# Spectral heat diffusion with an adjacency matrix, residual add and LayerNorm

A Trainium2 kernel in raw Bass, and a series of changes to it. Each change is traced through the code, then its result is given.

The kernel walks 64 groups of four 128 by 512 adjacency tiles. Tensor sums x transposed times adjacency into `y_ps` over eight groups per column block; Scalar copies that sum, Tensor transposes it, Vector scales it by exp(-evals·t), and Scalar and Vector split the result into `s_hi` and `s_lo`. Nine groups later (`LAG`) a second product multiplies s with transposed tiles into `o_ps`, and Vector adds it to `acc`; even groups are transposed by Tensor into `at_ps`, odd ones are reloaded and turned by Vector into `turned`. Every operand is split into a float32r high and low part and multiplied in three matmuls, with Vector or Pool making the low parts. Counting semaphores per tile order the engines, three `Fori` turns of 16 steps form the middle, and the last steps normalise the rows.

## The reference

~~~python
import numpy as np
import jax
import jax.numpy as jnp
def _softmax(x, axis=-1):
    return jax.nn.softmax(x, axis=axis)
def _gelu(x):
    return jax.nn.gelu(x, approximate=True)
def _silu(x):
    return jax.nn.silu(x)
def _sigmoid(x):
    return jax.nn.sigmoid(x)
def _layernorm(x, axis=-1, eps=1e-05):
    m = jnp.mean(x, axis=axis, keepdims=True)
    v = jnp.var(x, axis=axis, keepdims=True)
    return (x - m) / jnp.sqrt(v + eps)
def _scatter_add(tgt, idx, src, axis=0):
    return tgt.at[idx].add(src)
def _segment_sum(src, seg, n):
    return jax.ops.segment_sum(src, seg, n)
kernel_name = 'mk_adj_resnorm_d1_adj_r2_a5696c'
def setup_inputs(seed: int=0):
    np.random.seed(seed)
    _w = jnp.asarray
    def _rec_inputs():
        import jax
        import jax.numpy as jnp
        _gk = jax.random.key(seed)
        x = -0.0005207 + 1.001 * jax.random.normal(jax.random.fold_in(_gk, 1), (4096, 128), jnp.float32)
        _a = jax.random.bernoulli(jax.random.fold_in(_gk, 2), 0.000488281, (4096, 4096))
        _a = jnp.logical_or(_a, jnp.swapaxes(_a, -1, -2))
        _a = jnp.logical_or(_a, jnp.eye(4096, dtype=bool))
        _af = _a.astype(jnp.float32)
        _af = _af * jax.random.uniform(jax.random.fold_in(_gk, 3), (4096, 4096), jnp.float32, 0.05, 5.41998)
        adj = _af
        return (x, adj)
    x, adj = _rec_inputs()
    def _L0_gnn_setup():
        import jax, jax.numpy as jnp
        import numpy as np
        N = 4096
        C = 128
        key = jax.random.key(seed)
        k1, k2, k3 = jax.random.split(key, 3)
        x = jax.random.normal(k1, (N, C), dtype=jnp.float32)
        evals = jax.random.uniform(k2, (N,), dtype=jnp.float32)
        evecs = jax.random.normal(k3, (N, N), dtype=jnp.float32)
        t = jnp.ones((1,), dtype=jnp.float32)
        return {'x': x, 'evals': evals, 'evecs': evecs, 't': t}
    _L0_gnn_all = _L0_gnn_setup()
    _L0_gnn_in = {k: v for k, v in _L0_gnn_all.items() if k in ('evals', 't')}
    del _L0_gnn_all
    return {'x': x, 'adj': adj, 'L0_gnn_evals': _L0_gnn_in['evals'], 'L0_gnn_t': _L0_gnn_in['t']}
def reference(x, adj, L0_gnn_evals, L0_gnn_t):
    import jax
    import jax.numpy as jnp
    def _L0_gnn_ref(x, evals, evecs, t):
        import jax, jax.numpy as jnp
        import numpy as np
        N = 4096
        C = 128
        t_eff = jnp.clip(t[0], 1e-08, None)
        x_spec = jnp.einsum('nk,nc->kc', evecs, x)
        coefs = jnp.exp(-evals * t_eff)[:, None]
        out = jnp.einsum('nk,kc->nc', evecs, coefs * x_spec)
        return out
    x = _layernorm(x + _L0_gnn_ref(x, L0_gnn_evals, adj, L0_gnn_t), axis=-1)
    return x
_drawn_inputs = setup_inputs
def setup_inputs(seed=0):
    import zlib
    import numpy as np
    out = dict(_drawn_inputs(seed))
    spreads = {}
    factors = {}
    for name, (base, spread) in spreads.items():
        noise = np.random.default_rng([zlib.crc32(name.encode()), seed]).standard_normal(out[name].shape)
        drawn = base * np.exp(spread * noise) if base else spread * noise
        out[name] = jnp.asarray(drawn.astype(out[name].dtype))
    for name, factor in factors.items():
        out[name] = (out[name] * factor).astype(out[name].dtype)
    return out
~~~

## The kernel

This version passes the check below.

~~~python
from contextlib import ExitStack
import concourse.bass as bass
from concourse import mybir
F32 = mybir.dt.float32
F32R = mybir.dt.float32r
ALU = mybir.AluOpType
ACT = mybir.ActivationFunctionType
P = 128
Q = 32
W = 512
U = W // P
BUFFERS = 4
KEPT = 8
PASSING = 2
TURN = 16
EPS = 1e-5
T_MIN = 1e-8
def heat_layernorm(nc: bass.Bass, x: bass.AP, adj: bass.AP, evals: bass.AP, t: bass.AP, out: bass.AP):
    N, C = x.shape
    G = N // W
    B = N // W
    GROUPS = B * G
    TILES = GROUPS * U
    LAG = G + 1
    KT = N // P
    TURNS = (GROUPS - LAG) // TURN
    TT = TURN * U
    LEAD = LAG * U
    TAIL = TILES - LEAD
    assert C == P and N % W == 0 and TURN == 2 * G == 2 * KEPT and B % 2 == 0 and LAG % 2 == 1
    def rows(a, g):
        if g % 2 == 0:
            return a.rearrange("(g p u) c -> g p u c", p=P, u=U)[g]
        return a.rearrange("(g u p) c -> g p u c", p=P, u=U)[g]
    adj_by_quadrant = adj.rearrange("(g m r) k -> g r m k", r=Q, m=W // Q)
    with ExitStack() as ctx:
        def sb(name, shape, dt=F32):
            return ctx.enter_context(nc.sbuf_tensor(name, shape, dt))
        def sem(name):
            return ctx.enter_context(nc.semaphore(name))
        kept = sb("kept", [P, KEPT, U, W])
        passing = sb("passing", [P, PASSING, U, W])
        again = sb("again", [P, PASSING, W // Q, P])
        turned = sb("turned", [P, U, W])
        x_hi = sb("x_hi", [P, G, U, C], F32R)
        x_lo = sb("x_lo", [P, G, U, C], F32R)
        acc = sb("acc", [P, G, W])
        a_hi = sb("a_hi", [P, BUFFERS, W], F32R)
        a_lo = sb("a_lo", [P, BUFFERS, W], F32R)
        at_hi = sb("at_hi", [P, BUFFERS, W], F32R)
        at_lo = sb("at_lo", [P, BUFFERS, W], F32R)
        y_sb = sb("y_sb", [P, 2, W])
        s_hi = sb("s_hi", [P, 2, 2, U, C], F32R)
        s_lo = sb("s_lo", [P, 2, 2, U, C], F32R)
        ident = sb("ident", [P, P])
        evals_sb = sb("evals_sb", [KT, 2, P])
        t_sb = sb("t_sb", [KT, 1])
        neg_t = sb("neg_t", [KT, 1])
        coef_rows = sb("coef_rows", [KT, 2, P])
        coef = sb("coef", [P, 2, KT])
        eps_sb = sb("eps_sb", [P, 1])
        stats = sb("stats", [P, U, 6])
        mean_var = sb("mean_var", [P, 2, U, 2])
        std = sb("std", [P, 2, U])
        rstd = sb("rstd", [P, 2, U])
        shift = sb("shift", [P, 2, U])
        y_ps = ctx.enter_context(nc.psum_tensor("y_ps", [P, 2, W], F32))
        o_ps = ctx.enter_context(nc.psum_tensor("o_ps", [P, 2, W], F32))
        at_ps = ctx.enter_context(nc.psum_tensor("at_ps", [P, U, W], F32))
        x_loaded = [sem(f"x_loaded{g}") for g in range(G)]
        kept_loaded = [sem(f"kept_loaded{k}") for k in range(KEPT)]
        passing_loaded = [sem(f"passing_loaded{k}") for k in range(PASSING)]
        again_loaded = [sem(f"again_loaded{k}") for k in range(PASSING)]
        spectrum_loaded = sem("spectrum_loaded")
        out_stored = sem("out_stored")
        ident_zeroed = sem("ident_zeroed")
        ident_ready = sem("ident_ready")
        t_ready = sem("t_ready")
        eps_ready = sem("eps_ready")
        coef_rows_ready = sem("coef_rows_ready")
        coef_transposed = sem("coef_transposed")
        coef_ready = sem("coef_ready")
        x_hi_ready = sem("x_hi_ready")
        x_lo_ready = sem("x_lo_ready")
        x_transposed = sem("x_transposed")
        a_hi_ready = sem("a_hi_ready")
        a_lo_ready_dve = sem("a_lo_ready_dve")
        a_lo_ready_pool = sem("a_lo_ready_pool")
        first_done = sem("first_done")
        at_transposed = sem("at_transposed")
        at_turned = sem("at_turned")
        at_hi_ready = sem("at_hi_ready")
        at_lo_ready_dve = sem("at_lo_ready_dve")
        at_lo_ready_pool = sem("at_lo_ready_pool")
        second_done = sem("second_done")
        acc_written = sem("acc_written")
        y_copied = sem("y_copied")
        y_transposed = sem("y_transposed")
        s_scaled = sem("s_scaled")
        s_hi_ready = sem("s_hi_ready")
        s_ready = sem("s_ready")
        rows_transposed = sem("rows_transposed")
        stats_ready = sem("stats_ready")
        mean_var_ready = sem("mean_var_ready")
        std_ready = sem("std_ready")
        rstd_ready = sem("rstd_ready")
        shift_ready = sem("shift_ready")
        rows_ready = sem("rows_ready")
        def adj_tile(n):
            i = n // U
            return kept[:, i // 2 % KEPT, n % U] if i % 2 == 0 else passing[:, i // 2 % PASSING, n % U]
        def own(m):
            return m // U // 2 * U + m % U + 1
        def odd(m):
            return m // U % 2 == 1
        def on_pool(m):
            return m >= TAIL and odd(m)
        def pool_count(m):
            return sum(on_pool(k) for k in range(TAIL, m + 1))
        def finished(i):
            return i - LAG - 1 - (GROUPS - G)
        def s_made(i):
            return [(i // G - 1, i % G)] if i % G < 2 and G <= i <= GROUPS + 1 else []
        out_rows = [kept[:, 0:2].rearrange("p k u w -> p (k u) w")[:, g] for g in range(G)]
        block = ctx.enter_context(nc.Block())
        @block.sync
        def _(sp):
            def load_kept(i, turn=0):
                sp.dma_start(kept[:, i // 2 % KEPT], rows(adj, i % G)[:, :, bass.ts(turn * 2 + i // G, W)]
                             ).then_inc(kept_loaded[i // 2 % KEPT], 16)
            def load_passing(i, turn=0):
                sp.dma_start(passing[:, i // 2 % PASSING], rows(adj, i % G)[:, :, bass.ts(turn * 2 + i // G, W)]
                             ).then_inc(passing_loaded[i // 2 % PASSING], 16)
            def load_again(j, turn=0):
                for b in range(U):
                    columns = bass.ds(turn * (2 * W) + (j // G * W + b * P), P)
                    sp.dma_start(again[b * Q:(b + 1) * Q, j // 2 % PASSING], adj_by_quadrant[j % G, :, :, columns]
                                 ).then_inc(again_loaded[j // 2 % PASSING], 16)
            def step(i, turn=0):
                j = i - LAG
                if i % 2 == 1:
                    if 0 <= j and i + 7 < GROUPS:
                        sp.wait_ge(at_transposed, turn * (TT // 2) + own(j * U + U - 1))
                        load_kept(i + 7, turn)
                    if i + 4 < GROUPS:
                        sp.wait_ge(first_done, turn * TT + (i + 1) * U)
                        load_passing(i + 4, turn)
                elif 0 <= j and j + 4 < GROUPS:
                    sp.wait_ge(at_turned, turn * (TT // 2) + own(j * U + U - 1))
                    load_again(j + 4, turn)
            for i in range(LAG + 6):
                if i < G:
                    sp.dma_start(acc[:, i].rearrange("p (u c) -> p u c", u=U), rows(x, i)).then_inc(x_loaded[i], 16)
                if i % 2 == 0:
                    load_kept(i)
                elif i < 4:
                    load_passing(i)
                elif i <= LAG + 2:
                    step(i - 4)
                if i == LAG + 1:
                    load_again(1)
                if i == LAG + 3:
                    load_again(3)
            with sp.Fori(0, TURNS) as turn:
                for i in range(LAG, LAG + TURN):
                    step(i, turn)
            for i in range(LAG + TURNS * TURN, GROUPS + LAG):
                step(i)
            for g in range(G):
                sp.wait_ge(rows_ready, U * (g + 1))
                sp.dma_start(rows(out, g), out_rows[g].rearrange("p (u c) -> p u c", u=U)).then_inc(out_stored, 16)
            sp.wait_ge(out_stored, 16 * G)
        @block.gpsimd
        def _(pool):
            pool.memset(ident[:], 0.0).then_inc(ident_zeroed, 1)
            pool.wait_ge(ident_zeroed, 1)
            pool.affine_select(out=ident[:], in_=ident[:], compare_op=ALU.not_equal, fill=1.0, base=0,
                               pattern=[[-1, P]], channel_multiplier=1).then_inc(ident_ready, 1)
            def split_low(n, turn=0):
                pool.wait_ge(a_hi_ready, turn * TT + (n + 1))
                pool.tensor_tensor(a_lo[:, n % BUFFERS], adj_tile(n), a_hi[:, n % BUFFERS].bitcast(F32),
                                   ALU.subtract).then_inc(a_lo_ready_pool, 1)
            with pool.Fori(0, TURNS) as turn:
                for n in range(LEAD, LEAD + TT):
                    split_low(n, turn)
            for n in range(LEAD + TURNS * TT, TILES):
                split_low(n)
            for m in range(TAIL, TILES):
                if on_pool(m):
                    pool.wait_ge(at_hi_ready, m + 1)
                    pool.tensor_tensor(at_lo[:, m % BUFFERS], turned[:, m % U], at_hi[:, m % BUFFERS].bitcast(F32),
                                       ALU.subtract).then_inc(at_lo_ready_pool, 1)
        @block.scalar
        def _(act):
            act.dma_start(evals_sb[:, 0], evals.rearrange("(k p) -> k p", p=P)).then_inc(spectrum_loaded, 16)
            for b in range(B):
                act.dma_start(evals_sb[b * U:(b + 1) * U, 1].rearrange("k (b c) -> k b c", c=Q),
                              evals[b * W:(b + 1) * W].rearrange("(b k c) -> k b c", k=U, c=Q)
                              ).then_inc(spectrum_loaded, 16)
            act.dma_start(t_sb[:], t.rearrange("(a b) -> a b", a=1).to_broadcast([KT, 1])).then_inc(spectrum_loaded, 16)
            def split_high(n, turn=0):
                i = n // U
                if n % U == 0 and i % 2 == 0:
                    act.wait_ge(kept_loaded[i // 2 % KEPT], turn * 16 + 16 * (i // 2 // KEPT + 1))
                if n % U == 0 and i % 2 == 1:
                    act.wait_ge(passing_loaded[i // 2 % PASSING],
                                turn * (16 * TURN // 2 // PASSING) + 16 * (i // 2 // PASSING + 1))
                if n >= BUFFERS:
                    act.wait_ge(first_done, turn * TT + (n + 1 - BUFFERS))
                act.activation(a_hi[:, n % BUFFERS], adj_tile(n), ACT.Copy).then_inc(a_hi_ready, 1)
            def split_high_transposed(m, turn=0):
                if odd(m):
                    act.wait_ge(at_turned, turn * (TT // 2) + own(m))
                    act.wait_ge(second_done, turn * TT + (m + 1 - BUFFERS))
                    source = turned[:, m % U]
                else:
                    act.wait_ge(at_transposed, turn * (TT // 2) + own(m))
                    source = at_ps[:, m % U]
                act.activation(at_hi[:, m % BUFFERS], source, ACT.Copy).then_inc(at_hi_ready, 1)
            def copy_y(b, turn=0):
                act.wait_ge(first_done, turn * TT + G * U * (b + 1))
                if b >= 1:
                    act.wait_ge(s_ready, turn * 4 + 2 * b)
                act.activation(y_sb[:, 0], y_ps[:, b % 2], ACT.Copy).then_inc(y_copied, 1)
                act.activation(y_sb[:, 1].rearrange("p (k b c) -> p k b c", k=U, c=Q),
                               y_ps[:, b % 2].rearrange("p (b k c) -> p k b c", k=U, c=Q), ACT.Copy).then_inc(y_copied, 1)
            def split_s_high(b, order, turn=0):
                act.wait_ge(s_scaled, turn * 4 + (2 * b + order + 1))
                if b >= 2:
                    act.wait_ge(second_done, turn * TT + G * U * (b - 1))
                act.activation(s_hi[:, b % 2, order], y_sb[:, order].rearrange("p (u c) -> p u c", u=U), ACT.Copy).then_inc(s_hi_ready, 1)
            def deviation(g):
                act.wait_ge(mean_var_ready, g + 1)
                if g >= 2:
                    act.wait_ge(rstd_ready, g - 1)
                act.activation(std[:, g % 2], mean_var[:, g % 2, :, 1], ACT.Sqrt, bias=eps_sb[:]).then_inc(std_ready, 1)
            def normalise(g):
                act.wait_ge(shift_ready, g + 1)
                for u in range(U):
                    act.activation(out_rows[g][:, u * C:(u + 1) * C], y_ps[:, g % 2, u * C:(u + 1) * C], ACT.Identity,
                                   scale=rstd[:, g % 2, u:u + 1], bias=shift[:, g % 2, u:u + 1]).then_inc(rows_ready, 1)
            def step(i, turn=0):
                j = i - LAG
                for u in range(U):
                    if i < GROUPS:
                        split_high(i * U + u, turn)
                    for b, order in s_made(i):
                        if order == 0 and u == 2:
                            copy_y(b, turn)
                    if j >= 0:
                        split_high_transposed(j * U + u, turn)
                    for b, order in s_made(i - 1):
                        if u == 1:
                            split_s_high(b, order, turn)
                    if u == 1 and finished(i) >= 1:
                        deviation(finished(i) - 1)
                    if u == 3 and finished(i) >= 1:
                        normalise(finished(i) - 1)
            for g in range(G):
                act.wait_ge(x_loaded[g], 16)
                act.activation(x_hi[:, g], acc[:, g].rearrange("p (u c) -> p u c", u=U), ACT.Copy).then_inc(x_hi_ready, 1)
                step(g)
            act.wait_ge(spectrum_loaded, 16 * (B + 2))
            act.wait_ge(t_ready, 1)
            act.activation(coef_rows[:], evals_sb[:], ACT.Exp, scale=neg_t[:]).then_inc(coef_rows_ready, 1)
            step(G)
            with act.Fori(0, TURNS) as turn:
                for i in range(LAG, LAG + TURN):
                    step(i, turn)
            act.wait_ge(eps_ready, 1)
            for i in range(LAG + TURNS * TURN, GROUPS + LAG):
                step(i)
            deviation(G - 2)
            normalise(G - 2)
            deviation(G - 1)
            normalise(G - 1)
        @block.vector
        def _(dve):
            dve.memset(eps_sb[:], EPS).then_inc(eps_ready, 1)
            def split_low(n):
                dve.wait_ge(a_hi_ready, n + 1)
                dve.tensor_tensor(a_lo[:, n % BUFFERS], adj_tile(n), a_hi[:, n % BUFFERS].bitcast(F32),
                                  ALU.subtract).then_inc(a_lo_ready_dve, 1)
            def turn_tile(m, turn=0):
                j = m // U
                if m % U == 0:
                    dve.wait_ge(again_loaded[j // 2 % PASSING],
                                turn * (16 * U * TURN // 2 // PASSING) + 16 * U * (j // 2 // PASSING + 1))
                k = m % U
                dve.transpose(turned[:, m % U].rearrange("p (m r) -> p m r", r=Q),
                              again[:, j // 2 % PASSING, :, k * Q:(k + 1) * Q]).then_inc(at_turned, 1)
            def split_low_transposed(m, turn=0):
                dve.wait_ge(at_hi_ready, turn * TT + (m + 1))
                dve.tensor_tensor(at_lo[:, m % BUFFERS], turned[:, m % U] if odd(m) else at_ps[:, m % U],
                                  at_hi[:, m % BUFFERS].bitcast(F32), ALU.subtract).then_inc(at_lo_ready_dve, 1)
            def accumulate(j, turn=0):
                dve.wait_ge(second_done, turn * TT + U * (j + 1))
                dve.tensor_tensor(acc[:, j % G], o_ps[:, j % 2], acc[:, j % G], ALU.add).then_inc(acc_written, 1)
            def scale_s(b, order, turn=0):
                dve.wait_ge(y_transposed, turn * 4 + (2 * b + order + 1))
                c = coef[:, order, bass.ds(turn * (2 * U) + b * U, U)].unsqueeze(2).to_broadcast([P, U, C])
                dve.tensor_tensor(y_sb[:, order].rearrange("p (u c) -> p u c", u=U),
                                  y_ps[:, b % 2].rearrange("p (u c) -> p u c", u=U), c, ALU.mult).then_inc(s_scaled, 1)
            def split_s_low(b, order, turn=0):
                dve.wait_ge(s_hi_ready, turn * 4 + (2 * b + order + 1))
                dve.tensor_tensor(s_lo[:, b % 2, order], y_sb[:, order].rearrange("p (u c) -> p u c", u=U),
                                  s_hi[:, b % 2, order].bitcast(F32), ALU.subtract).then_inc(s_ready, 1)
            def statistics(g):
                dve.wait_ge(rows_transposed, g + 1)
                for u in range(U):
                    dve.bn_stats(stats[:, u], y_ps[:, g % 2, u * C:(u + 1) * C]).then_inc(stats_ready, 1)
                dve.wait_ge(stats_ready, U * (g + 1))
                if g >= 2:
                    dve.wait_ge(std_ready, g - 1)
                for u in range(U):
                    last = dve.bn_aggr(mean_var[:, g % 2, u], stats[:, u])
                last.then_inc(mean_var_ready, 1)
            def shift_and_scale(g):
                dve.wait_ge(std_ready, g + 1)
                if g >= 2:
                    dve.wait_ge(rows_ready, U * (g - 1))
                dve.reciprocal(rstd[:, g % 2], std[:, g % 2]).then_inc(rstd_ready, 1)
                dve.wait_ge(rstd_ready, g + 1)
                dve.scalar_tensor_tensor(shift[:, g % 2], mean_var[:, g % 2, :, 0], -1.0, rstd[:, g % 2],
                                         ALU.mult, ALU.mult).then_inc(shift_ready, 1)
            def tile_step(i, u, turn=0):
                j = i - LAG
                m = j * U + u
                for b, order in s_made(i):
                    if u == 3:
                        scale_s(b, order, turn)
                for b, order in s_made(i - 1):
                    if u == 0:
                        split_s_low(b, order, turn)
                if u == 0 and finished(i) >= 1:
                    shift_and_scale(finished(i) - 1)
                if u == 3 and finished(i) >= 0:
                    statistics(finished(i))
                if j >= 0 and m + 2 < TILES and not on_pool(m + 2):
                    split_low_transposed(m + 2, turn)
                if j >= 0 and m + 4 < TILES and odd(m + 4):
                    turn_tile(m + 4, turn)
            def step(i, turn=0):
                for u in range(1, U):
                    tile_step(i, u, turn)
                tile_step(i + 1, 0, turn)
                if i >= LAG:
                    accumulate(i - LAG, turn)
            for g in range(G):
                dve.wait_ge(x_hi_ready, g + 1)
                dve.tensor_tensor(x_lo[:, g], acc[:, g].rearrange("p (u c) -> p u c", u=U),
                                  x_hi[:, g].bitcast(F32), ALU.subtract).then_inc(x_lo_ready, 1)
                for n in range(g * U, (g + 1) * U):
                    split_low(n)
                dve.wait_ge(x_transposed, g + 1)
                dve.wait_ge(x_lo_ready, g + 1)
                dve.tensor_copy(acc[:, g], at_ps[:, g % U]).then_inc(acc_written, 1)
            dve.wait_ge(spectrum_loaded, 16 * (B + 2))
            dve.tensor_scalar(neg_t[:], t_sb[:], T_MIN, -1.0, ALU.max, ALU.mult).then_inc(t_ready, 1)
            for n in range(G * U, LEAD):
                split_low(n)
            dve.wait_ge(coef_transposed, 1)
            dve.tensor_copy(coef[:].rearrange("p o k -> p (o k)"), o_ps[:, 0, 0:2 * KT]).then_inc(coef_ready, 1)
            dve.wait_ge(coef_ready, 1)
            for u in range(U):
                tile_step(G, u)
            split_low_transposed(0)
            split_low_transposed(1)
            tile_step(LAG, 0)
            with dve.Fori(0, TURNS) as turn:
                for i in range(LAG, LAG + TURN):
                    step(i, turn)
            for i in range(LAG + TURNS * TURN, GROUPS + LAG):
                step(i)
            statistics(G - 1)
            shift_and_scale(G - 1)
        @block.tensor
        def _(pe):
            pe.wait_ge(ident_ready, 1)
            def transpose_tiles(m):
                for u in range(U):
                    last = pe.transpose(at_ps[:, m % U, u * P:(u + 1) * P],
                                        kept[:, m // U // 2 % KEPT, u, m % U * P:(m % U + 1) * P], ident[:])
                last.then_inc(at_transposed, 1)
            def first_product(n, turn=0):
                i, y = n // U, y_ps[:, n // U // G % 2]
                g, u = i % G, n % U
                first, end = g == 0 and u == 0, g == G - 1 and u == U - 1
                hi, lo = a_hi[:, n % BUFFERS], a_lo[:, n % BUFFERS]
                pe.wait_ge(a_hi_ready, turn * TT + (n + 1))
                if first and i // G >= 2:
                    pe.wait_ge(s_scaled, turn * 4 + 2 * (i // G - 1))
                pe.matmul(y, x_hi[:, g, u], hi, start=first, stop=False)
                pe.matmul(y, x_lo[:, g, u], hi, start=False, stop=False)
                if n < LEAD:
                    pe.wait_ge(a_lo_ready_dve, n + 1)
                else:
                    pe.wait_ge(a_lo_ready_pool, turn * TT + (n + 1 - LEAD))
                pe.matmul(y, x_hi[:, g, u], lo, start=False, stop=end).then_inc(first_done, 1)
            def second_product(m, turn=0):
                j, k, o = m // U, m % U, o_ps[:, m // U % 2]
                s_h, s_l = s_hi[:, j // G % 2, j % 2, k], s_lo[:, j // G % 2, j % 2, k]
                hi, lo = at_hi[:, m % BUFFERS], at_lo[:, m % BUFFERS]
                if k == 0:
                    if j % G < 2:
                        pe.wait_ge(s_ready, turn * 4 + (2 * (j // G) + j % G + 1))
                    pe.wait_ge(acc_written, turn * TURN + (G + j - 1))
                pe.wait_ge(at_hi_ready, turn * TT + (m + 1))
                pe.matmul(o, s_h, hi, start=k == 0, stop=False)
                pe.matmul(o, s_l, hi, start=False, stop=False)
                if on_pool(m):
                    pe.wait_ge(at_lo_ready_pool, pool_count(m))
                elif m >= TAIL:
                    pe.wait_ge(at_lo_ready_dve, m + 1 - pool_count(m))
                else:
                    pe.wait_ge(at_lo_ready_dve, turn * TT + (m + 1))
                pe.matmul(o, s_h, lo, start=False, stop=k == U - 1).then_inc(second_done, 1)
            def transpose_y(b, order, turn=0):
                pe.wait_ge(y_copied, turn * 4 + 2 * (b + 1))
                if order == 1:
                    pe.wait_ge(s_scaled, turn * 4 + (2 * b + 1))
                for k in range(U):
                    last = pe.transpose(y_ps[:, b % 2, k * C:(k + 1) * C], y_sb[:, order, k * P:(k + 1) * P], ident[:])
                last.then_inc(y_transposed, 1)
            def transpose_rows(g):
                pe.wait_ge(acc_written, GROUPS + g + 1)
                if g >= 2:
                    pe.wait_ge(rows_ready, U * (g - 1))
                for u in range(U):
                    last = pe.transpose(y_ps[:, g % 2, u * C:(u + 1) * C], acc[:, g, u * P:(u + 1) * P], ident[:])
                last.then_inc(rows_transposed, 1)
            def step(i, turn=0):
                j = i - LAG
                for u in range(U):
                    m = j * U + u
                    if j >= 0 and m + 3 < TILES and not odd(m + 3):
                        transpose_tiles(m + 3)
                    if i < GROUPS:
                        first_product(i * U + u, turn)
                    for b, order in s_made(i):
                        if u == 1:
                            transpose_y(b, order, turn)
                    if j >= 0:
                        second_product(m, turn)
                    if u == 1 and finished(i) >= 0:
                        transpose_rows(finished(i))
            for g in range(G):
                pe.wait_ge(x_loaded[g], 16)
                if g >= U:
                    pe.wait_ge(acc_written, g - U + 1)
                for u in range(U):
                    last = pe.transpose(at_ps[:, g % U, u * P:(u + 1) * P], acc[:, g, u * C:(u + 1) * C], ident[:])
                last.then_inc(x_transposed, 1)
                pe.wait_ge(x_lo_ready, g + 1)
                step(g)
            pe.wait_ge(coef_rows_ready, 1)
            for order in range(2):
                last = pe.transpose(o_ps[:, 0, order * KT:(order + 1) * KT], coef_rows[:, order],
                                    ident[0:KT, 0:KT])
            last.then_inc(coef_transposed, 1)
            step(G)
            pe.wait_ge(acc_written, G)
            for m in range(3):
                transpose_tiles(m)
            with pe.Fori(0, TURNS) as turn:
                for i in range(LAG, LAG + TURN):
                    step(i, turn)
            for i in range(LAG + TURNS * TURN, GROUPS + LAG):
                step(i)
            transpose_rows(G - 1)
def kernel(x, adj, L0_gnn_evals, L0_gnn_t):
    import numpy as np
    from concourse import bacc
    from concourse.bass_utils import run_bass_kernel_spmd
    nc = bacc.Bacc("TRN2", target_bir_lowering=False, num_devices=1)
    given = {"x": x, "adj": adj, "evals": L0_gnn_evals, "t": L0_gnn_t}
    arrays = {name: np.ascontiguousarray(a) for name, a in given.items()}
    ins = [nc.dram_tensor(name, a.shape, mybir.dt.from_np(a.dtype), kind="ExternalInput").ap()
           for name, a in arrays.items()]
    out = nc.dram_tensor("out", arrays["x"].shape, F32, kind="ExternalOutput").ap()
    heat_layernorm(nc, *ins, out)
    return run_bass_kernel_spmd(nc, [arrays], core_ids=[0]).results[0]["out"]
~~~

## The check

Each version is built for the chip and then run in the instruction-level simulator with its race detector on. The run must end, and the outputs must be finite and agree with the reference within bounds. A version can fail by a data race (a PSUM bank conflict among them), a semaphore race, a deadlock, NaN or inf, wrong values, a read of memory that it has not written, or a refusal by the build. The simulator fills memory that was never written with NaN and refuses most reads of bytes that still belong to an earlier tile.

## Change 1, to the kernel above

~~~diff
--- before.py
+++ after.py
@@ -198,6 +198,9 @@
                               evals[b * W:(b + 1) * W].rearrange("(b k c) -> k b c", k=U, c=Q)
                               ).then_inc(spectrum_loaded, 16)
             act.dma_start(t_sb[:], t.rearrange("(a b) -> a b", a=1).to_broadcast([KT, 1])).then_inc(spectrum_loaded, 16)
+            act.wait_ge(spectrum_loaded, 16 * (B + 2))
+            act.wait_ge(t_ready, 1)
+            act.activation(coef_rows[:], evals_sb[:], ACT.Exp, scale=neg_t[:]).then_inc(coef_rows_ready, 1)
             def split_high(n, turn=0):
                 i = n // U
                 if n % U == 0 and i % 2 == 0:
@@ -249,8 +252,8 @@
                             copy_y(b, turn)
                     if j >= 0:
                         split_high_transposed(j * U + u, turn)
-                    for b, order in s_made(i - 1):
-                        if u == 1:
+                    for b, order in s_made(i):
+                        if u == 3:
                             split_s_high(b, order, turn)
                     if u == 1 and finished(i) >= 1:
                         deviation(finished(i) - 1)
@@ -277,6 +280,8 @@
         @block.vector
         def _(dve):
             dve.memset(eps_sb[:], EPS).then_inc(eps_ready, 1)
+            dve.wait_ge(spectrum_loaded, 16 * (B + 2))
+            dve.tensor_scalar(neg_t[:], t_sb[:], T_MIN, -1.0, ALU.max, ALU.mult).then_inc(t_ready, 1)
             def split_low(n):
                 dve.wait_ge(a_hi_ready, n + 1)
                 dve.tensor_tensor(a_lo[:, n % BUFFERS], adj_tile(n), a_hi[:, n % BUFFERS].bitcast(F32),
@@ -323,29 +328,25 @@
                 dve.wait_ge(rstd_ready, g + 1)
                 dve.scalar_tensor_tensor(shift[:, g % 2], mean_var[:, g % 2, :, 0], -1.0, rstd[:, g % 2],
                                          ALU.mult, ALU.mult).then_inc(shift_ready, 1)
-            def tile_step(i, u, turn=0):
+            def step(i, turn=0):
                 j = i - LAG
-                m = j * U + u
-                for b, order in s_made(i):
-                    if u == 3:
-                        scale_s(b, order, turn)
-                for b, order in s_made(i - 1):
-                    if u == 0:
-                        split_s_low(b, order, turn)
-                if u == 0 and finished(i) >= 1:
-                    shift_and_scale(finished(i) - 1)
-                if u == 3 and finished(i) >= 0:
-                    statistics(finished(i))
-                if j >= 0 and m + 2 < TILES and not on_pool(m + 2):
-                    split_low_transposed(m + 2, turn)
-                if j >= 0 and m + 4 < TILES and odd(m + 4):
-                    turn_tile(m + 4, turn)
-            def step(i, turn=0):
-                for u in range(1, U):
-                    tile_step(i, u, turn)
-                tile_step(i + 1, 0, turn)
-                if i >= LAG:
-                    accumulate(i - LAG, turn)
+                for u in range(U):
+                    m = j * U + u
+                    for b, order in s_made(i):
+                        if u == 2:
+                            scale_s(b, order, turn)
+                        if u == 3:
+                            split_s_low(b, order, turn)
+                    if u == 0 and finished(i) >= 1:
+                        shift_and_scale(finished(i) - 1)
+                    if u == 3 and finished(i) >= 0:
+                        statistics(finished(i))
+                    if j >= 0 and m + 2 < TILES and not on_pool(m + 2):
+                        split_low_transposed(m + 2, turn)
+                    if j >= 0 and m + 4 < TILES and odd(m + 4):
+                        turn_tile(m + 4, turn)
+                if j >= 0:
+                    accumulate(j, turn)
             for g in range(G):
                 dve.wait_ge(x_hi_ready, g + 1)
                 dve.tensor_tensor(x_lo[:, g], acc[:, g].rearrange("p (u c) -> p u c", u=U),
@@ -355,23 +356,21 @@
                 dve.wait_ge(x_transposed, g + 1)
                 dve.wait_ge(x_lo_ready, g + 1)
                 dve.tensor_copy(acc[:, g], at_ps[:, g % U]).then_inc(acc_written, 1)
-            dve.wait_ge(spectrum_loaded, 16 * (B + 2))
-            dve.tensor_scalar(neg_t[:], t_sb[:], T_MIN, -1.0, ALU.max, ALU.mult).then_inc(t_ready, 1)
+                if g == 0:
+                    dve.wait_ge(coef_transposed, 1)
+                    dve.tensor_copy(coef[:].rearrange("p o k -> p (o k)"), o_ps[:, 0, 0:2 * KT]).then_inc(coef_ready, 1)
             for n in range(G * U, LEAD):
                 split_low(n)
-            dve.wait_ge(coef_transposed, 1)
-            dve.tensor_copy(coef[:].rearrange("p o k -> p (o k)"), o_ps[:, 0, 0:2 * KT]).then_inc(coef_ready, 1)
             dve.wait_ge(coef_ready, 1)
-            for u in range(U):
-                tile_step(G, u)
+            step(G)
             split_low_transposed(0)
             split_low_transposed(1)
-            tile_step(LAG, 0)
             with dve.Fori(0, TURNS) as turn:
                 for i in range(LAG, LAG + TURN):
                     step(i, turn)
             for i in range(LAG + TURNS * TURN, GROUPS + LAG):
                 step(i)
+            shift_and_scale(G - 2)
             statistics(G - 1)
             shift_and_scale(G - 1)
         @block.tensor
@@ -451,13 +450,14 @@
                 for u in range(U):
                     last = pe.transpose(at_ps[:, g % U, u * P:(u + 1) * P], acc[:, g, u * C:(u + 1) * C], ident[:])
                 last.then_inc(x_transposed, 1)
+                if g == 0:
+                    pe.wait_ge(coef_rows_ready, 1)
+                    for order in range(2):
+                        last = pe.transpose(o_ps[:, 0, order * KT:(order + 1) * KT], coef_rows[:, order],
+                                            ident[0:KT, 0:KT])
+                    last.then_inc(coef_transposed, 1)
                 pe.wait_ge(x_lo_ready, g + 1)
                 step(g)
-            pe.wait_ge(coef_rows_ready, 1)
-            for order in range(2):
-                last = pe.transpose(o_ps[:, 0, order * KT:(order + 1) * KT], coef_rows[:, order],
-                                    ident[0:KT, 0:KT])
-            last.then_inc(coef_transposed, 1)
             step(G)
             pe.wait_ge(acc_written, G)
             for m in range(3):
~~~

The exponential coefficients are also prepared at the start, the earlier Exp remaining alongside, and each `split_s_high` and `split_s_low` moves into the step of its `scale_s`, with the Vector steps regrouped. Two things are to be checked: whether the second write of `coef_rows` is ordered after the transposes that read it, and whether `transpose_y`, `scale_s`, `split_s_high` and `split_s_low` wait on one another without a cycle.

In the `g == 0` pass Tensor waits `pe.wait_ge(coef_rows_ready, 1)`, transposes `coef_rows` into `o_ps`, and only then runs `step(0)`, whose products raise `first_done`. Scalar reaches the later Exp after `step(7)`, where `split_high(31)` waited for `first_done` at 28. The Trainium skill ("TensorE: Matmul & The Clock Gate") states that matmuls complete in program order, so by then the transposes are done. The second write is ordered, and no line waits for `coef_rows_ready` at 2.

For block b take step i = 8(b+1), with j = i - 9. Scalar's `copy_y` at `u == 2` waits for `first_done` at 4i, all from earlier steps. Tensor's `transpose_y` at `u == 1` waits for that copy, and Vector's `scale_s` at `u == 2` for the transpose. Ahead of `scale_s` Vector needs `at_hi_ready` at 4j+4, which Scalar raises at `u == 3` before `split_s_high`. `split_s_high` waits for `scale_s`, and `split_s_low` at `u == 3` for `split_s_high`. In step i+1 `transpose_y` needs `s_scaled` at 2b+1, already raised. The rest repeats there. None of these waits needs a line that stands behind it on its own path, so no cycle closes.

Verdict: it passes the check.

Result: the version passed the check.

## Change 2, on top of change 1

~~~diff
--- before.py
+++ after.py
@@ -248,7 +248,7 @@
                     if i < GROUPS:
                         split_high(i * U + u, turn)
                     for b, order in s_made(i):
-                        if order == 0 and u == 2:
+                        if order == 0 and u == 1:
                             copy_y(b, turn)
                     if j >= 0:
                         split_high_transposed(j * U + u, turn)
@@ -263,9 +263,6 @@
                 act.wait_ge(x_loaded[g], 16)
                 act.activation(x_hi[:, g], acc[:, g].rearrange("p (u c) -> p u c", u=U), ACT.Copy).then_inc(x_hi_ready, 1)
                 step(g)
-            act.wait_ge(spectrum_loaded, 16 * (B + 2))
-            act.wait_ge(t_ready, 1)
-            act.activation(coef_rows[:], evals_sb[:], ACT.Exp, scale=neg_t[:]).then_inc(coef_rows_ready, 1)
             step(G)
             with act.Fori(0, TURNS) as turn:
                 for i in range(LAG, LAG + TURN):
~~~

It moves `copy_y` one tile earlier, to `u == 1`, and removes the second computation of `coef_rows` after the scalar group loop. Two things are to be checked: whether `copy_y` at its new place still reads a finished `y_ps` without blocking work that `first_done` or `s_ready` depends on, and whether the one remaining increment of `coef_rows_ready` satisfies its waiter.

One block has 8 groups of 4 products, so `copy_y(b)` waits for `first_done` at 32(b+1), which is 4i in step i = 8(b+1). The last of these, product 4i-1, belongs to Tensor's step i-1, and Scalar made its high part there; its low part needs only that high part. Still behind `copy_y` on Scalar are the transposed tile 4j+1 and the high parts from 4i+2 on; Tensor's path to product 4i-1 uses none of them. Products of step i go to the other `y_ps` bank. From b = 1 the copy needs `s_ready` at 2b, which Vector raised in step 8b+1, seven steps back. The copy reads finished sums and holds up nothing it waits for.

`pe.wait_ge(coef_rows_ready, 1)` stands once, under `g == 0`. The Exp ahead of Scalar's group loop adds that 1. It needs `spectrum_loaded` at 160, ten loads of 16 that Scalar has issued before it, and `t_ready`, which Vector raises at its start after the same 160. No Tensor instruction lies upstream, so the waiter is released.

Verdict: it passes the check.

Result: the version passed the check.

## Change 3, to the kernel above

~~~diff
--- before.py
+++ after.py
@@ -117,6 +117,8 @@
             return m >= TAIL and odd(m)
         def pool_count(m):
             return sum(on_pool(k) for k in range(TAIL, m + 1))
+        def at_tile(m):
+            return turned[:, m % U] if on_pool(m) else at_ps[:, m % U]
         def finished(i):
             return i - LAG - 1 - (GROUPS - G)
         def s_made(i):
@@ -192,12 +194,13 @@
                                        ALU.subtract).then_inc(at_lo_ready_pool, 1)
         @block.scalar
         def _(act):
-            act.dma_start(evals_sb[:, 0], evals.rearrange("(k p) -> k p", p=P)).then_inc(spectrum_loaded, 16)
-            for b in range(B):
-                act.dma_start(evals_sb[b * U:(b + 1) * U, 1].rearrange("k (b c) -> k b c", c=Q),
-                              evals[b * W:(b + 1) * W].rearrange("(b k c) -> k b c", k=U, c=Q)
-                              ).then_inc(spectrum_loaded, 16)
-            act.dma_start(t_sb[:], t.rearrange("(a b) -> a b", a=1).to_broadcast([KT, 1])).then_inc(spectrum_loaded, 16)
+            def load_spectrum():
+                act.dma_start(evals_sb[:, 0], evals.rearrange("(k p) -> k p", p=P)).then_inc(spectrum_loaded, 16)
+                for b in range(B):
+                    act.dma_start(evals_sb[b * U:(b + 1) * U, 1].rearrange("k (b c) -> k b c", c=Q),
+                                  evals[b * W:(b + 1) * W].rearrange("(b k c) -> k b c", k=U, c=Q)
+                                  ).then_inc(spectrum_loaded, 16)
+                act.dma_start(t_sb[:], t.rearrange("(a b) -> a b", a=1).to_broadcast([KT, 1])).then_inc(spectrum_loaded, 16)
             def split_high(n, turn=0):
                 i = n // U
                 if n % U == 0 and i % 2 == 0:
@@ -212,11 +215,9 @@
                 if odd(m):
                     act.wait_ge(at_turned, turn * (TT // 2) + own(m))
                     act.wait_ge(second_done, turn * TT + (m + 1 - BUFFERS))
-                    source = turned[:, m % U]
                 else:
                     act.wait_ge(at_transposed, turn * (TT // 2) + own(m))
-                    source = at_ps[:, m % U]
-                act.activation(at_hi[:, m % BUFFERS], source, ACT.Copy).then_inc(at_hi_ready, 1)
+                act.activation(at_hi[:, m % BUFFERS], at_tile(m), ACT.Copy).then_inc(at_hi_ready, 1)
             def copy_y(b, turn=0):
                 act.wait_ge(first_done, turn * TT + G * U * (b + 1))
                 if b >= 1:
@@ -260,6 +261,11 @@
                 act.wait_ge(x_loaded[g], 16)
                 act.activation(x_hi[:, g], acc[:, g].rearrange("p (u c) -> p u c", u=U), ACT.Copy).then_inc(x_hi_ready, 1)
                 step(g)
+                if g == 1:
+                    load_spectrum()
+                act.wait_ge(x_transposed, g + 1)
+                act.wait_ge(x_lo_ready, g + 1)
+                act.activation(acc[:, g], at_ps[:, g % U], ACT.Copy).then_inc(acc_written, 1)
             act.wait_ge(spectrum_loaded, 16 * (B + 2))
             act.wait_ge(t_ready, 1)
             act.activation(coef_rows[:], evals_sb[:], ACT.Exp, scale=neg_t[:]).then_inc(coef_rows_ready, 1)
@@ -286,12 +292,14 @@
                 if m % U == 0:
                     dve.wait_ge(again_loaded[j // 2 % PASSING],
                                 turn * (16 * U * TURN // 2 // PASSING) + 16 * U * (j // 2 // PASSING + 1))
+                if not on_pool(m):
+                    dve.wait_ge(at_lo_ready_dve, turn * TT + (m - U + 1))
                 k = m % U
-                dve.transpose(turned[:, m % U].rearrange("p (m r) -> p m r", r=Q),
+                dve.transpose(at_tile(m).rearrange("p (m r) -> p m r", r=Q),
                               again[:, j // 2 % PASSING, :, k * Q:(k + 1) * Q]).then_inc(at_turned, 1)
             def split_low_transposed(m, turn=0):
                 dve.wait_ge(at_hi_ready, turn * TT + (m + 1))
-                dve.tensor_tensor(at_lo[:, m % BUFFERS], turned[:, m % U] if odd(m) else at_ps[:, m % U],
+                dve.tensor_tensor(at_lo[:, m % BUFFERS], at_tile(m),
                                   at_hi[:, m % BUFFERS].bitcast(F32), ALU.subtract).then_inc(at_lo_ready_dve, 1)
             def accumulate(j, turn=0):
                 dve.wait_ge(second_done, turn * TT + U * (j + 1))
@@ -352,9 +360,6 @@
                                   x_hi[:, g].bitcast(F32), ALU.subtract).then_inc(x_lo_ready, 1)
                 for n in range(g * U, (g + 1) * U):
                     split_low(n)
-                dve.wait_ge(x_transposed, g + 1)
-                dve.wait_ge(x_lo_ready, g + 1)
-                dve.tensor_copy(acc[:, g], at_ps[:, g % U]).then_inc(acc_written, 1)
             dve.wait_ge(spectrum_loaded, 16 * (B + 2))
             dve.tensor_scalar(neg_t[:], t_sb[:], T_MIN, -1.0, ALU.max, ALU.mult).then_inc(t_ready, 1)
             for n in range(G * U, LEAD):
~~~

Odd tiles outside the Pool tail are now transposed into `at_ps` instead of `turned`, the initial `acc` copies move to Scalar, and the spectrum loads are issued later. Two things are to be checked: whether each `at_ps` bank is fully read before `turn_tile` or `transpose_tiles` rewrites it, and whether `acc_written`, now incremented by two engines, still orders every `acc` use.

Bank m % 4 of `at_ps` takes tile m-4, then tile m. For odd tiles below `TAIL` = 220, `turn_tile(m)` waits for `at_lo_ready_dve` at m-3: Vector has low-split tile m-4, and that split had waited for `at_hi_ready`, Scalar's read. Vector issued it two tile steps earlier, so the wait ends. `transpose_tiles(m + 3)` overwrites the bank of tile m-1; just before it `second_product(m - 1)` waited for `at_lo_ready_dve` at m. From 220 on, odd tiles live in `turned`, and the bank holds an even tile read long before. Every bank is fully read first.

Scalar writes `acc[:, g]` after `x_transposed` and `x_lo_ready` at g+1, so Tensor and Vector have read x from it. Tensor's bank reuse from g = 4 waits for `acc_written` at g-3, Scalar's copy. Eight copies make 8. Vector's first `accumulate` needs `second_done` at 4, and Tensor makes no second product before `pe.wait_ge(acc_written, G)`. Scalar's increments all precede Vector's, so G + j - 1 keeps its meaning. The loads at `g == 1` precede every wait for 160.

Verdict: it passes the check.

Result: the version passed the check.

## Change 4, on top of change 2

~~~diff
--- before.py
+++ after.py
@@ -293,7 +293,7 @@
                               again[:, j // 2 % PASSING, :, k * Q:(k + 1) * Q]).then_inc(at_turned, 1)
             def split_low_transposed(m, turn=0):
                 dve.wait_ge(at_hi_ready, turn * TT + (m + 1))
-                dve.tensor_tensor(at_lo[:, m % BUFFERS], turned[:, m % U] if odd(m) else at_ps[:, m % U],
+                dve.tensor_tensor(at_lo[:, m % BUFFERS], turned[:, m % 2] if odd(m) else at_ps[:, m % U],
                                   at_hi[:, m % BUFFERS].bitcast(F32), ALU.subtract).then_inc(at_lo_ready_dve, 1)
             def accumulate(j, turn=0):
                 dve.wait_ge(second_done, turn * TT + U * (j + 1))
~~~

In `split_low_transposed`, the slot of `turned` read for odd tiles is now chosen by `m % 2` instead of `m % U`. Two things are to be checked: whether the slot read for tile `m` is the one `turn_tile` filled and `split_high_transposed` rounded, and whether that slot is not rewritten by a later `turn_tile` before the subtraction reads it.

`turn_tile(m)` writes `turned[:, m % U]`, one of four slots, and `split_high_transposed` rounds that same slot into `at_hi`. The low split of an odd tile now reads `turned[:, m % 2]`. For m % 4 of 0 or 1 this is the same slot. For m % 4 of 2 it is slot 0 and for 3 it is slot 1, which hold tile m-2 of the same group. `at_lo` becomes tile m-2 minus the rounded tile m.

The next writer of that slot is `turn_tile(m + 6)`, in the following step. Between the two stands `accumulate`, whose wait on `second_done` covers tile m, and that product waited for this low split. The read is ordered and finds complete data of the wrong tile.

`second_product` adds s_h·hi, s_l·hi and s_h·lo, and hi + lo is now tile m-2. Vector low-splits the 27 odd groups from 1 to 53, two such tiles in each, so 54 tiles multiply their part of s with another tile's adjacency entries. The sums pass through `acc` into the LayerNorm: wrong values.

Verdict: it gives wrong values.

Result: the version gave wrong values.

~~~text
output 0 (4096, 128): relative error 5.144e-01 (under 2e-2 is asked for); farthest at (2803, 48): -2.5418612957000732 for 1.902236819267273
~~~

## Change 5, on top of change 3

~~~diff
--- before.py
+++ after.py
@@ -235,11 +235,10 @@
                 if g >= 2:
                     act.wait_ge(rstd_ready, g - 1)
                 act.activation(std[:, g % 2], mean_var[:, g % 2, :, 1], ACT.Sqrt, bias=eps_sb[:]).then_inc(std_ready, 1)
-            def normalise(g):
+            def normalise(g, u):
                 act.wait_ge(shift_ready, g + 1)
-                for u in range(U):
-                    act.activation(out_rows[g][:, u * C:(u + 1) * C], y_ps[:, g % 2, u * C:(u + 1) * C], ACT.Identity,
-                                   scale=rstd[:, g % 2, u:u + 1], bias=shift[:, g % 2, u:u + 1]).then_inc(rows_ready, 1)
+                act.activation(out_rows[g][:, u * C:(u + 1) * C], y_ps[:, g % 2, u * C:(u + 1) * C], ACT.Identity,
+                               scale=rstd[:, g % 2, u:u + 1], bias=shift[:, g % 2, u:u + 1]).then_inc(rows_ready, 1)
             def step(i, turn=0):
                 j = i - LAG
                 for u in range(U):
@@ -256,7 +255,9 @@
                     if u == 1 and finished(i) >= 1:
                         deviation(finished(i) - 1)
                     if u == 3 and finished(i) >= 1:
-                        normalise(finished(i) - 1)
+                        normalise(finished(i) - 1, 0)
+                    if u < 3 and finished(i) >= 2:
+                        normalise(finished(i) - 2, u + 1)
             for g in range(G):
                 act.wait_ge(x_loaded[g], 16)
                 act.activation(x_hi[:, g], acc[:, g].rearrange("p (u c) -> p u c", u=U), ACT.Copy).then_inc(x_hi_ready, 1)
@@ -276,10 +277,12 @@
             act.wait_ge(eps_ready, 1)
             for i in range(LAG + TURNS * TURN, GROUPS + LAG):
                 step(i)
-            deviation(G - 2)
-            normalise(G - 2)
-            deviation(G - 1)
-            normalise(G - 1)
+            for u in range(1, U):
+                normalise(G - 3, u)
+            for g in (G - 2, G - 1):
+                deviation(g)
+                for u in range(U):
+                    normalise(g, u)
         @block.vector
         def _(dve):
             dve.memset(eps_sb[:], EPS).then_inc(eps_ready, 1)
@@ -292,14 +295,12 @@
                 if m % U == 0:
                     dve.wait_ge(again_loaded[j // 2 % PASSING],
                                 turn * (16 * U * TURN // 2 // PASSING) + 16 * U * (j // 2 // PASSING + 1))
-                if not on_pool(m):
-                    dve.wait_ge(at_lo_ready_dve, turn * TT + (m - U + 1))
                 k = m % U
-                dve.transpose(at_tile(m).rearrange("p (m r) -> p m r", r=Q),
+                dve.transpose(turned[:, m % U].rearrange("p (m r) -> p m r", r=Q),
                               again[:, j // 2 % PASSING, :, k * Q:(k + 1) * Q]).then_inc(at_turned, 1)
             def split_low_transposed(m, turn=0):
                 dve.wait_ge(at_hi_ready, turn * TT + (m + 1))
-                dve.tensor_tensor(at_lo[:, m % BUFFERS], at_tile(m),
+                dve.tensor_tensor(at_lo[:, m % BUFFERS], turned[:, m % U] if odd(m) else at_ps[:, m % U],
                                   at_hi[:, m % BUFFERS].bitcast(F32), ALU.subtract).then_inc(at_lo_ready_dve, 1)
             def accumulate(j, turn=0):
                 dve.wait_ge(second_done, turn * TT + U * (j + 1))
~~~

It spreads the four parts of `normalise` over two steps and returns `turn_tile` and `split_low_transposed` to `turned` for odd tiles. Two things are to be checked: whether the `rows_ready` waits in `transpose_rows` and `shift_and_scale` can still be met in time, and whether `split_high_transposed`, through `at_tile`, reads the buffer that `turn_tile` fills for every odd tile.

Part 0 of group g is issued at `u == 3` of step 67+g and parts 1 to 3 at `u` 0 to 2 of step 68+g, so `rows_ready` still rises four per group in order; the closing lines issue the last eleven, and the closing `transpose_rows(G - 1)` needs only the first three of these. `transpose_rows(g)` waits for 4(g-1) at `u == 1` of step 66+g. Scalar finishes group g-2 at `u == 2` of that step, behind the high split of tile 4j+2, which needs only products and transposes of the previous step. `shift_and_scale(g)` asks for the same count one step later. Both waits are met.

For odd tiles below 220 `at_tile(m)` is `at_ps[:, m % U]`, holding tile m-4, while `turn_tile` fills `turned`. The wait for `second_done` at m-3 puts Scalar's read after Vector's read of that bank, and `transpose_tiles(m + 4)` follows a wait for `at_hi_ready` at m+1. `at_hi` is thus a wrong tile, but `at_lo` is `turned` minus that `at_hi`. The three matmuls give s_h·tile + s_l·hi; only s_l, an F32R rounding remainder, meets the wrong tile. The shift is of rounding size.

Verdict: it passes the check.

Result: the version passed the check.

## Change 6, on top of change 2

~~~diff
--- before.py
+++ after.py
@@ -188,7 +188,7 @@
             for m in range(TAIL, TILES):
                 if on_pool(m):
                     pool.wait_ge(at_hi_ready, m + 1)
-                    pool.tensor_tensor(at_lo[:, m % BUFFERS], turned[:, m % U], at_hi[:, m % BUFFERS].bitcast(F32),
+                    pool.tensor_tensor(at_lo[:, m % BUFFERS], turned[:, m % 2], at_hi[:, m % BUFFERS].bitcast(F32),
                                        ALU.subtract).then_inc(at_lo_ready_pool, 1)
         @block.scalar
         def _(act):
~~~

In the Pool tail loop, the subtraction that makes `at_lo` now reads slot `m % 2` of `turned` instead of slot `m % U`. Two things are to be checked: whether the wait on `at_hi_ready` still ensures that the slot read is complete and not being rewritten, and whether that slot holds the tile from which `at_hi` was made.

Pool's subtraction for tile m waits for `at_hi_ready` at m+1. Scalar rounds in tile order and takes each odd tile after `at_turned` at own(m), so all turned tiles through m are complete by then. The slot m % 2 is next written one step later at the earliest turn that uses it, after Vector's `accumulate` has waited for `second_done` through m's group; those products waited for this subtraction through `at_lo_ready_pool`. The read is complete and undisturbed.

`turn_tile(m)` writes `turned[:, m % U]`, and Scalar rounds that slot. For m % 4 of 0 or 1 Pool reads the same one. For m % 4 of 2 it reads slot 0 and for 3 slot 1, where tile m-2 lies. `at_lo` is then tile m-2 minus the rounded tile m, so hi + lo is tile m-2.

`on_pool` holds for groups 55, 57, 59, 61 and 63, which gives ten such tiles of twenty. Their second products add another tile's adjacency entries to the `acc` rows of groups 7, 1, 3, 5 and 7 modulo 8. The normalised rows come out with wrong values.

Verdict: it gives wrong values.

Result: the version gave wrong values.

~~~text
output 0 (4096, 128): relative error 2.197e-01 (under 2e-2 is asked for); farthest at (3619, 21): 2.021801710128784 for -2.020383834838867
~~~

## Change 7, on top of change 2

~~~diff
--- before.py
+++ after.py
@@ -41,7 +41,7 @@
         kept = sb("kept", [P, KEPT, U, W])
         passing = sb("passing", [P, PASSING, U, W])
         again = sb("again", [P, PASSING, W // Q, P])
-        turned = sb("turned", [P, U, W])
+        turned = sb("turned", [P, 2, W])
         x_hi = sb("x_hi", [P, G, U, C], F32R)
         x_lo = sb("x_lo", [P, G, U, C], F32R)
         acc = sb("acc", [P, G, W])
@@ -188,7 +188,7 @@
             for m in range(TAIL, TILES):
                 if on_pool(m):
                     pool.wait_ge(at_hi_ready, m + 1)
-                    pool.tensor_tensor(at_lo[:, m % BUFFERS], turned[:, m % U], at_hi[:, m % BUFFERS].bitcast(F32),
+                    pool.tensor_tensor(at_lo[:, m % BUFFERS], turned[:, m % 2], at_hi[:, m % BUFFERS].bitcast(F32),
                                        ALU.subtract).then_inc(at_lo_ready_pool, 1)
         @block.scalar
         def _(act):
@@ -215,7 +215,7 @@
                 if odd(m):
                     act.wait_ge(at_turned, turn * (TT // 2) + own(m))
                     act.wait_ge(second_done, turn * TT + (m + 1 - BUFFERS))
-                    source = turned[:, m % U]
+                    source = turned[:, m % 2]
                 else:
                     act.wait_ge(at_transposed, turn * (TT // 2) + own(m))
                     source = at_ps[:, m % U]
@@ -288,12 +288,15 @@
                 if m % U == 0:
                     dve.wait_ge(again_loaded[j // 2 % PASSING],
                                 turn * (16 * U * TURN // 2 // PASSING) + 16 * U * (j // 2 // PASSING + 1))
+                before = m - 2 if m % U >= 2 else m - 2 - U
+                if on_pool(before):
+                    dve.wait_ge(at_lo_ready_pool, pool_count(before))
                 k = m % U
-                dve.transpose(turned[:, m % U].rearrange("p (m r) -> p m r", r=Q),
+                dve.transpose(turned[:, m % 2].rearrange("p (m r) -> p m r", r=Q),
                               again[:, j // 2 % PASSING, :, k * Q:(k + 1) * Q]).then_inc(at_turned, 1)
             def split_low_transposed(m, turn=0):
                 dve.wait_ge(at_hi_ready, turn * TT + (m + 1))
-                dve.tensor_tensor(at_lo[:, m % BUFFERS], turned[:, m % U] if odd(m) else at_ps[:, m % U],
+                dve.tensor_tensor(at_lo[:, m % BUFFERS], turned[:, m % 2] if odd(m) else at_ps[:, m % U],
                                   at_hi[:, m % BUFFERS].bitcast(F32), ALU.subtract).then_inc(at_lo_ready_dve, 1)
             def accumulate(j, turn=0):
                 dve.wait_ge(second_done, turn * TT + U * (j + 1))
~~~

It shrinks `turned` to two slots, indexes every access by `m % 2`, and makes `turn_tile` wait on `at_lo_ready_pool` when tile `before` belongs to Pool. Two things are to be checked: whether all reads of tile `before` on Scalar, Vector and Pool finish before its slot is rewritten, and whether the new wait closes no cycle among the engines.

In Vector's `step`, `split_low_transposed(m + 2, turn)` is followed at once by `turn_tile(m + 4, turn)`. With two slots, tiles m+2 and m+4 share slot m % 2. When m+2 is the first or second tile of an odd group, both are odd tiles: the first pair is 4 and 6. Scalar's read of tile 4 is finished, since the low split waited for `at_hi_ready` at 5. Pool's reads, from tile 220 on, are covered by `pool_count(before)`.

Vector's own read is not covered. For tile 6 `before` is 4, `on_pool(4)` is false, and `m % U` is 2, so `turn_tile(6)` has no wait at all. It overwrites slot 0 right behind the subtraction that reads slot 0. The Trainium skill ("VectorE: DVE Perf Modes") says that the flush between two Vector instructions is no data fence, and no count of `at_lo_ready_dve` is awaited. This is a data race.

The Pool wait closes no cycle: for tile 222 it needs tile 220, whose rounding needs `at_turned` at 109 and `second_done` at 217, neither depending on the held turn.

Verdict: it fails with a data race.

Result: the version failed with a data race.

~~~text
RaceCondition: Single-core race (core 0)
WRITE(turned) without proper synchronization with prior op READ(turned) which is DVE instruction #65, but this WRITE is only synchronized with DVE instructions through #64.
Prior Instruction I-1977 : DVE TensorTensor wait:S[at_hi_ready]>=R[DVE_tmp_1974] out=[dt.float32r@at_lo_set:[[2048, 128], [1, 512]]] in=[dt.float32@turned_set:[[1024, 128], [1, 512]], dt.float32@at_hi_set:[[2048, 128], [1, 512]]] op=AluOpType.subtract  update:S[at_lo_ready_dve]++1
Current Instruction I-1978 : DVE StreamTranspose out=[dt.float32@turned_set:[[1024, 128], [1, 512]]] in=[dt.float32@again_set+64:[[4096, 128], [128, 16], [1, 32]]]  update:S[at_turned]++1
~~~

## Change 8, on top of change 3

~~~diff
--- before.py
+++ after.py
@@ -299,7 +299,7 @@
                               again[:, j // 2 % PASSING, :, k * Q:(k + 1) * Q]).then_inc(at_turned, 1)
             def split_low_transposed(m, turn=0):
                 dve.wait_ge(at_hi_ready, turn * TT + (m + 1))
-                dve.tensor_tensor(at_lo[:, m % BUFFERS], at_tile(m),
+                dve.tensor_tensor(at_lo[:, m % BUFFERS], turned[:, m % U] if odd(m) else at_ps[:, m % U],
                                   at_hi[:, m % BUFFERS].bitcast(F32), ALU.subtract).then_inc(at_lo_ready_dve, 1)
             def accumulate(j, turn=0):
                 dve.wait_ge(second_done, turn * TT + U * (j + 1))
@@ -360,6 +360,9 @@
                                   x_hi[:, g].bitcast(F32), ALU.subtract).then_inc(x_lo_ready, 1)
                 for n in range(g * U, (g + 1) * U):
                     split_low(n)
+                dve.wait_ge(x_transposed, g + 1)
+                dve.wait_ge(x_lo_ready, g + 1)
+                dve.tensor_copy(acc[:, g], at_ps[:, g % U]).then_inc(acc_written, 1)
             dve.wait_ge(spectrum_loaded, 16 * (B + 2))
             dve.tensor_scalar(neg_t[:], t_sb[:], T_MIN, -1.0, ALU.max, ALU.mult).then_inc(t_ready, 1)
             for n in range(G * U, LEAD):
~~~

`split_low_transposed` reads `turned` for every odd tile again, and Vector's initial copies from `at_ps` into `acc` are added alongside Scalar's. Two things are to be checked: whether `turn_tile` fills `turned` for every odd tile that `split_low_transposed` reads from it, and whether the two copies into each `acc` group leave `acc_written` at the counts its waiters expect.

`turn_tile(m)` writes `at_tile(m)`, which is `turned` only for odd tiles from 220 on and `at_ps` below. `split_low_transposed` now reads `turned[:, m % U]` for every odd tile. Tile 4 is the first, and no line has filled `turned` by then: a read of unwritten memory, but in the second-product phase, after all the group loops.

In pass g = 0 of those loops Scalar waits for `x_transposed` and `x_lo_ready` at 1 and copies `at_ps[:, 0]` into `acc[:, 0]`. Vector waits for the same two counts and copies the same bank into the same `acc` group. The last Scalar count Vector has awaited is `a_hi_ready` at 4, from `split_high(3)`, which precedes Scalar's copy. Nothing orders the two reads of one bank over all 128 partitions. The Trainium skill ("PSUM — Partial Sum Buffer") says that two engines on one bank and quadrant collide, reads against reads included.

The two writes of `acc` are unordered as well, and `acc_written` would reach 16 where its waiters count on 8. The bank conflict comes first, in the first pass.

Verdict: it fails with a data race.

Result: the version failed with a data race.

~~~text
PsumBankConflict: PSUM bank conflict (core 0): DVE READ(at_ps) and the earlier Activation READ(at_ps) both use PSUM bank 4, partitions 0-31, and nothing orders them: the earlier instruction is Activation instruction #6 and engine DVE is only synchronized with Activation instructions through #5. Two engines may not access one 2048-byte PSUM bank within the same 32-partition quadrant at the same time, reads included and whether or not their bytes overlap (here partitions 0-127 on Activation and 0-127 on DVE): the bank is one single-ported RAM per partition and the hardware does not arbitrate. On trn2 the NEFF runs to completion and NRT reports TRAINIUM_NC_ERROR_TYPE_PSUM_COLLISION (NRT_EXEC_COMPLETED_WITH_ERR, code 1004), a colliding read can return corrupted data and a colliding Activation or DVE write is mostly dropped; measured for every pairing of a PE write, an Activation read or write and a DVE read or write in one block, clean across quadrants and across banks. Order the two with a semaphore wait, or put them on different banks. (neuron-cc's scheduler fences such pairs, in a pass concourse does not run; Tile serializes the accesses to each PSUM bank.)
[cut]
~~~
